# A change to a kernel

A Trainium2 kernel in raw Bass. Each change is traced through the code before it is run; then its result is given, and at the end why.

## The inputs

From the reference program:

~~~python
kernel_name = 'mk_flamingo_gated_d1_seqx_r8_37eb9a'
~~~

The reference program's inputs, by name, type and shape:

~~~text
x: float32 [8, 100, 128]
ctx_512: float32 [8, 1444, 64]
g_xattn: float32 [1]
g_ffn: float32 [1]
L0_xattn_Wq: float32 [128, 1024]
L0_xattn_Wk: float32 [64, 1024]
L0_xattn_Wv: float32 [64, 1024]
L0_xattn_Wo: float32 [1024, 128]
L0_xattn_bo: float32 [128]
L0_ffn_w_gate: float32 [352, 128]
L0_ffn_w_up: float32 [352, 128]
L0_ffn_w_down: float32 [128, 352]
~~~

## The kernel

This version passes the check below. Parts that the changes do not touch are left out, as marked.

~~~python
from contextlib import ExitStack
import concourse.bass as bass
from concourse import mybir
F32 = mybir.dt.float32
F32R = mybir.dt.float32r
I32 = mybir.dt.int32
ALU = mybir.AluOpType
ACT = mybir.ActivationFunctionType
AX = mybir.AxisListType
B, N, D = 8, 100, 128
M, C = 1444, 64
H = 16
INNER = H * C
F = 352
BLOCK = 16
HG = H // 2
ROWS = HG * N
HALF = ROWS // 2
GROUPS = 2 * B
CHUNKS = 12
PFULL = M // CHUNKS
EXTRA = M - PFULL * CHUNKS
CROWS = [PFULL + (c < EXTRA) for c in range(CHUNKS)]
COFF = [sum(CROWS[:c]) for c in range(CHUNKS + 1)]
TILES, TROWS = 7, 116
TSIZE = [min(TROWS, ROWS - t * TROWS) for t in range(TILES)]
MAXC = [0, 482, 964, M]
PROBS = 6
SLOTS = 2 * CHUNKS
SCORE_BANKS, RING_BANKS = 2, 4
SUM_V = [0, 3, 9, 10, 11]
SUM_P = [1, 2, 4, 5, 6, 7, 8]
ADDS_V, ADDS_P = len(SUM_V), len(SUM_P) - 1
LAST_SUM_V, LAST_SUM_P = [0, 3, 6, 9, 10, 11], [1, 2, 4, 5, 7, 8]
assert all(CROWS[c] == CROWS[0] for c in SUM_V[:2] + SUM_P[:2] + LAST_SUM_V[:2] + LAST_SUM_P[:2])
EPS = 1e-5
EXPONENT = 0x7F800000
HALF_BIT = 0x00400000
FT = [128, 128, 96]
WALL = 3 * D + 3 * D + F
LINKS = 9
MAX_SLOTS = {1: 1, 2: 1, 4: 1, 5: 2, 7: 3, 8: 2, 10: 2, 11: 2, 12: 1, 13: 2, 14: 1, 15: 1, 16: 1, 17: 1}
FFN_SLOTS = {2: ('zT', 0), 4: ('gate', 0), 6: ('up', 0), 19: ('hT', 0), 20: ('hT', 1), 22: ('down', 0)}
W_SLOTS = {slot: ("wT", i) for i, slot in enumerate(FFN_SLOTS)}
POST_SLOTS = {6: ('sum', 0), 8: ('proj', 0), 10: ('proj', 1)}
CTX_SLOTS = {14: ('ctx', 0), 15: ('ctx', 1), 18: ('ctx', 2)}
XT_SLOT = 20
MAX_TILES_SLOT = 17
SHIFT_SLOT = 20
LN2_SLOTS = [12, 13, 17]
Z_SLOTS = [19, 19, 20, 21, 21, 21, 22, 22, 22]
SIGMOID_SLOTS = [5, 6]
H_SLOTS = [7, 8, 9, 10, 11, 12, 13, 14, 16]
ADD_LAG, LAST_ADD_SLOT = 3, 0
def ring_keys(g, slot):
# ... lines 56 to 59 left out
    if g % 2 and slot in FFN_SLOTS:
        keys += [(FFN_SLOTS if g >= 3 else W_SLOTS)[slot]]
    if g % 2 == 0 and g + 2 < GROUPS and slot in CTX_SLOTS:
        keys += [CTX_SLOTS[slot]]
# ... lines 64 to 67 left out
    if pre and slot in MAX_SLOTS:
        done = sum(n for s, n in MAX_SLOTS.items() if s < slot)
        keys += [("max", u) for u in range(done, done + MAX_SLOTS[slot])]
    if pre and slot == SHIFT_SLOT:
        keys += [("shift", 0)]
    return keys
START = [("wkT", 0), ("wqT", 0), ("xT", 0), ("A", 0), ("ctx", 0), ("q", 0), ("ctx", 1)]
BETWEEN = {1: ('ctx', 2), 4: ('wqT', 1), 7: ('A', 1), 9: ('wvT', 0), 13: ('vo', 0), 14: ('vo', 1), 16: ('vo', 2), 20: ('vo', 3)}
for _u in range(3 * TILES):
    START += ([BETWEEN[_u]] if _u in BETWEEN else []) + [("max", _u)]
START += [("shift", 0)]
FINISH = [("proj", 0), ("proj", 1), ("sum", 0), ("zT", 0), ("gate", 0), ("up", 0), ("hT", 0), ("hT", 1), ("down", 0)]
def number_ring():
    index, n = {}, 0
    for key in START:
        index[(-1, key)] = n
        n += 1
    for g in range(GROUPS):
        for slot in range(SLOTS):
            for key in ring_keys(g, slot):
                index[(g, key)] = n
                n += 1
    for key in FINISH:
        index[(GROUPS, key)] = n
        n += 1
    return index
RING = number_ring()
RING_PER_LOOP = RING[(6, ("q", 0))] - RING[(2, ("q", 0))]
# ... lines 96 to 101 left out
class Turn:
    def __init__(self, g, p=0):
        self.g, self.p = g, p
    def count(self, per_group, plus):
        return per_group * self.g + plus + (4 * per_group) * self.p
    def batch(self, ahead=0):
        return self.g // 2 + ahead + 2 * self.p
    def parity(self, ahead=0):
        return (self.g // 2 + ahead) % 2
    def fills(self, ahead=0):
        return (self.g // 2 + ahead) // 2 + 1 + self.p
    def ring(self, key):
        i = RING[(self.g, key)]
        assert self.g >= 1 or isinstance(self.p, int)
        return i % RING_BANKS, i // RING_BANKS + 1 + (RING_PER_LOOP // RING_BANKS) * self.p
    def before(self):
        return Turn(self.g - 1, self.p)
def xattn_ffn(nc, x, ctx_in, g_xattn, g_ffn, Wq, Wk, Wv, Wo, bo, w_gate, w_up, w_down, out):
    with ExitStack() as es:
        def sb(name, shape, dt=F32):
            return es.enter_context(nc.sbuf_tensor(name, shape, dt))
        def sem(name):
            return es.enter_context(nc.semaphore(name))
        scores = es.enter_context(nc.psum_tensor("scores", [128, SCORE_BANKS, 512], F32))
        attn = es.enter_context(nc.psum_tensor("attn", [128, 2, 512], F32))
        ring = es.enter_context(nc.psum_tensor("ring", [128, RING_BANKS, 512], F32))
        ident = sb("ident", [128, 128])
        ones = sb("ones", [128, 2])
        minus_half = sb("minus_half", [128, 1])
        eps = sb("eps", [128, 1])
        unused = sb("unused", [128, 2])
        shift_mask = sb("shift_mask", [128, TILES, TROWS])
        tanh_x = sb("tanh_x", [128, 1])
        tanh_f = sb("tanh_f", [128, 1])
        bo_bc = sb("bo_bc", [128, D])
        wq = sb("wq", [128, INNER])
        wk = sb("wk", [C, INNER])
        wv = sb("wv", [C, INNER])
        wo = sb("wo", [128, HG, D])
        wqT = sb("wqT", [128, HG, D])
        wkT = sb("wkT", [128, HG, 2, C])
        wvT = sb("wvT", [128, HG, 2, C])
        a_all = sb("a_all", [128, H, C])
        vo = sb("vo", [128, H, D])
        w_raw = sb("w_raw", [128, WALL])
        w_fp4 = sb("w_fp4", [128, WALL])
        w_abs = sb("w_abs", [128, WALL])
        w_t = sb("w_t", [128, WALL])
        w_small = sb("w_small", [128, 2, WALL // BLOCK])
        gateT = sb("gateT", [128, F])
        upT = sb("upT", [128, F])
        downT = sb("downT", [128, 3, D])
        ctx_n = sb("ctx_n", [128, 2, CHUNKS, 2, C])
        k_hl = [sb(f"k_hl{i}", [128, M], F32R) for i in range(2)]
        k_h1 = [sb(f"k_h1{i}", [128, M], F32R) for i in range(2)]
# ... lines 157 to 159 left out
        maxes = sb("maxes", [128, TILES])
        probs = sb("probs", [128, PROBS, ROWS])
        acc_v = sb("acc_v", [128, 2, ROWS])
        acc_p = sb("acc_p", [128, 2, ROWS])
        attn_sb = sb("attn_sb", [128, ROWS])
        rsum = sb("rsum", [128, HG])
# ... lines 166 to 190 left out
        small_in = sem("small_in")
        x_loaded = [sem(f"x_loaded{i}") for i in range(2)]
        ctx_loaded = [sem(f"ctx_loaded{i}") for i in range(2)]
        consts_set = sem("consts_set")
        consts_v = sem("consts_v")
        gates_set = sem("gates_set")
        ring_full = [sem(f"ring_full{i}") for i in range(RING_BANKS)]
        ring_free = [sem(f"ring_free{i}") for i in range(RING_BANKS)]
        q_hi_done = sem("q_hi_done")
        k_hi_done = sem("k_hi_done")
        ctx_copied = sem("ctx_copied")
        max_done = sem("max_done")
        scores_full = sem("scores_full")
        probs_full = sem("probs_full")
        pv_done = sem("pv_done")
        attn_copied = sem("attn_copied")
        sum_v = sem("sum_v")
        sum_p = sem("sum_p")
        norm_done = sem("norm_done")
        head_done = sem("head_done")
        last_done = [sem(f"last_done{k}") for k in range(2)]
        ln1_stats = sem("ln1_stats")
        ln1_eps = sem("ln1_eps")
        ln1_rstd = sem("ln1_rstd")
        ln1_done = sem("ln1_done")
        res_done = sem("res_done")
        tbo_done = sem("tbo_done")
        ln2_stats = sem("ln2_stats")
        ln2_eps = sem("ln2_eps")
        ln2_rstd = sem("ln2_rstd")
        ln2_done = sem("ln2_done")
        wq4 = sem("wq4")
        zq4 = sem("zq4")
        hq4 = sem("hq4")
        sigmoid_done = sem("sigmoid_done")
        hid_done = sem("hid_done")
        stored = [sem(f"stored{i}") for i in range(2)]
        block = es.enter_context(nc.Block())
        def wait_reads(engine, *uses, own=None):
            last = {}
            for t, key in uses:
                bank, n = t.ring(key)
                if bank != own and (bank not in last or RING[(t.g, key)] > last[bank][0]):
                    last[bank] = (RING[(t.g, key)], n)
            for bank, (_, n) in last.items():
                engine.wait_ge(ring_free[bank], n)
        def chunks_of(g):
            return (LAST_SUM_V, LAST_SUM_P) if g == GROUPS - 1 else (SUM_V, SUM_P)
        def own_adds(t, which):
            own = len(chunks_of(t.g - 1)[which]) - 1
            return t.count((ADDS_V, ADDS_P)[which], own - (ADDS_V, ADDS_P)[which])
        def added(t, c, back=0):
            by_v, by_p = chunks_of(t.g - back)
            own, per, done = (by_v, ADDS_V, sum_v) if c in by_v else (by_p, ADDS_P, sum_p)
            return done, t.count(per, max(own.index(c), 1) - per * back)
        def all_groups(engine, group, finish):
            for g in (0, 1):
                group(Turn(g))
            with engine.Fori(0, (GROUPS - 4) // 4) as p:
                for g in (2, 3, 4, 5):
                    group(Turn(g, p))
            for g in (GROUPS - 2, GROUPS - 1):
                group(Turn(g))
            finish(Turn(GROUPS))
        def fp4(engine, link, src, dst, mag, step, small, rows, links, base):
            n = src.shape[1] // BLOCK
            blocks = lambda a: a.rearrange("p (n k) -> p n k", k=BLOCK)
            scale, inv = small[0:rows, 0, 0:n], small[0:rows, 1, 0:n]
            wide = lambda a: a.rearrange("p (n o) -> p n o", o=1).to_broadcast([rows, n, BLOCK])
            if link > 0:
                engine.wait_ge(links, base + link)
            if link == 0:
                op = engine.tensor_reduce(scale, blocks(src), AX.X, ALU.max, apply_absolute_value=True)
            elif link == 1:
                op = engine.tensor_scalar(scale, scale, 1.0 / 6.0, 1e-12, ALU.mult, ALU.max)
            elif link == 2:
                op = engine.reciprocal(inv, scale)
# ... lines 268 to 271 left out
            elif link == 5:
                op = engine.tensor_scalar(step, step, 1.5, 2.0 ** 22, ALU.max, ALU.mult)
            elif link == 6:
                op = engine.scalar_tensor_tensor(out=mag, in0=mag, scalar=1.0 - 2.0 ** -24, in1=step, op0=ALU.mult, op1=ALU.add)
            elif link == 7:
                op = engine.tensor_tensor(mag, mag, step, ALU.subtract)
            else:
                op = engine.tensor_tensor(blocks(dst), blocks(mag), wide(scale), ALU.mult)
            op.then_inc(links, 1)
        def weights_fp4(engine, link):
            if link == 0:
                engine.wait_ge(ffn_in, 80)
            fp4(engine, link, w_raw[:, :], w_fp4[:, :], w_abs[:, :], w_t[:, :], w_small, 128, wq4, 0)
        def swiglu(engine, t, step):
            if step == 0:
                wait_reads(engine, (t, ("gate", 0)))
                engine.tensor_tensor(e_gate[0:N, :], e_gate[0:N, :], ones[0:N, 0:1].to_broadcast([N, F]), ALU.add).then_inc(hid_done, 1)
            elif step == 1:
                wait_reads(engine, (t, ("up", 0)))
                engine.tensor_tensor(hid[0:N, :], gate[0:N, :], up[0:N, :], ALU.mult).then_inc(hid_done, 1)
            else:
                engine.wait_ge(hid_done, 3 * t.batch() - 1)
                engine.wait_ge(sigmoid_done, 2 * t.batch())
                engine.tensor_tensor(hid[0:N, :], hid[0:N, :], e_gate[0:N, :], ALU.mult).then_inc(hid_done, 1)
        @block.sync
        def _(sp):
            def load_ctx(b, par):
                for i in range(2):
                    sp.dma_start(ctx_n[0:PFULL, par, :, i, :], ctx_in[b, 0:PFULL * CHUNKS, :].rearrange("(p c) d -> p c d", c=CHUNKS)).then_inc(ctx_loaded[par], 16)
                    sp.dma_start(ctx_n[PFULL:PFULL + 1, par, 0:EXTRA, i, :], ctx_in[b, PFULL * CHUNKS:M, :].rearrange("(p c) d -> p c d", c=EXTRA)).then_inc(ctx_loaded[par], 16)
            def load_x(b, par):
                sp.dma_start(x_in[0:N, par, :], x[b, :, :]).then_inc(x_loaded[par], 16)
            sp.dma_start(wk[:, :], Wk).then_inc(wk_in, 16)
            sp.dma_start(wq[:, :], Wq).then_inc(wq_in, 16)
            load_x(0, 0)
            load_ctx(0, 0)
            sp.dma_start(tanh_x[:, :], g_xattn.partition_broadcast(128)).then_inc(small_in, 16)
            sp.dma_start(tanh_f[:, :], g_ffn.partition_broadcast(128)).then_inc(small_in, 16)
            sp.dma_start(bo_bc[:, :], bo.partition_broadcast(128)).then_inc(small_in, 16)
            sp.dma_start(wv[:, :], Wv).then_inc(wvo_in, 16)
            sp.dma_start(wo[:, :, :], Wo.rearrange("(j p) n -> p j n", p=128)).then_inc(wvo_in, 16)
            sp.wait_ge(consts_v, 3)
            for i, w in enumerate((w_gate, w_up)):
                at = w_raw[:, i * 3 * D:(i + 1) * 3 * D].rearrange("p (k n) -> p k n", k=3)
                sp.dma_start(at[:, 0:2, :], w[0:256, :].rearrange("(k p) n -> p k n", p=128)).then_inc(ffn_in, 16)
                sp.dma_start(at[0:FT[2], 2, :], w[256:F, :]).then_inc(ffn_in, 16)
            sp.dma_start(w_raw[:, 6 * D:], w_down).then_inc(ffn_in, 16)
            def store(t):
                b, par = t.batch(-1), t.parity(-1)
                wait_reads(sp, (t, ("down", 0)))
                sp.dma_start(out[b, :, :], y_out[0:N, par, :]).then_inc(stored[par], 16)
            def group(t):
                if t.g % 2 == 0 and t.g + 2 < GROUPS:
                    if t.g >= 2:
                        sp.wait_ge(res_done, t.batch())
                        sp.wait_ge(ln1_done, t.batch())
                    load_x(t.batch(1), t.parity(1))
                    if t.g >= 2:
                        sp.wait_ge(pv_done, t.count(12, 0))
                    load_ctx(t.batch(1), t.parity(1))
                if t.g % 2 and t.g >= 3:
                    store(t)
            def finish(t):
                store(t)
                for par in range(2):
                    sp.wait_ge(stored[par], 16 * (B // 2 + 1))
            all_groups(sp, group, finish)
        @block.gpsimd
        def _(pool):
            pool.memset(ident[:, :], 0.0).then_inc(consts_set, 1)
            pool.memset(ones[:, :], 1.0).then_inc(consts_set, 1)
            pool.memset(minus_half[:, :], -0.5).then_inc(consts_set, 1)
            pool.memset(eps[:, :], EPS).then_inc(consts_set, 1)
            pool.wait_ge(consts_set, 4)
            pool.affine_select(out=ident[:, :], in_=ident[:, :], compare_op=ALU.not_equal, fill=1.0, base=0,
                               pattern=[[-1, 128]], channel_multiplier=1).then_inc(consts_set, 1)
            def rstd_of(stat, which, stats_sem, count, eps_sem, rstd_sem, done):
                pool.wait_ge(stats_sem, count)
                pool.tensor_tensor(stat[0:N, 7:8], stat[0:N, 7:8], eps[0:N, :], ALU.add).then_inc(eps_sem, 1)
                pool.wait_ge(eps_sem, done)
                pool.tensor_tensor(rstd[0:N, which:which + 1], stat[0:N, 7:8], minus_half[0:N, :], ALU.pow).then_inc(rstd_sem, 1)
            def add_heads(t, step):
                if step == 0:
                    wait_reads(pool, (t, ("proj", 0)), (t, ("proj", 1)))
                else:
                    pool.wait_ge(head_done, t.count(4, step - 4))
                if step < 3:
                    n = 4 >> step
                    pool.tensor_tensor(head_out[0:N, 0:n, :], head_out[0:N, 0:n, :], head_out[0:N, n:2 * n, :], ALU.add).then_inc(head_done, 1)
                else:
                    par = (t.g - 1) // 2 % 2
                    old = x_res if t.g % 2 else y
                    pool.tensor_tensor(y[0:N, par, :], old[0:N, par, :], head_out[0:N, 0, :], ALU.add).then_inc(head_done, 1)
            def residual(b, par, fills):
                pool.wait_ge(x_loaded[par], 16 * fills)
                pool.tensor_tensor(x_res[0:N, par, :], x_in[0:N, par, :], bo_bc[0:N, :], ALU.add).then_inc(res_done, 1)
            rstd_of(stats[:, 0, :], 0, ln1_stats, 2, ln1_eps, ln1_rstd, 1)
            pool.memset(shift_mask[:, :, :], 0.0).then_inc(consts_set, 1)
            pool.wait_ge(consts_set, 6)
            pool.affine_select(out=shift_mask[:, :, :], in_=shift_mask[:, :, :], compare_op=ALU.not_equal, fill=-1.0,
                               base=-C, pattern=[[-1, TILES], [0, TROWS]], channel_multiplier=1).then_inc(consts_set, 1)
            pool.wait_ge(consts_set, 7)
            for par in range(2):
                pool.memset(k_h1[par][C:C + TILES, :].bitcast(F32), 1.0).then_inc(consts_set, 1)
            pool.wait_ge(consts_set, 9)
            for par in range(2):
                pool.memset(y_out[:, par, :], 0.0).then_inc(stored[par], 16)
            pool.wait_ge(gates_set, 2)
            pool.tensor_tensor(bo_bc[:, :], bo_bc[:, :], tanh_x[:, 0:1].to_broadcast([128, D]), ALU.mult).then_inc(tbo_done, 1)
            pool.wait_ge(tbo_done, 1)
            residual(0, 0, 1)
            def add(t, c):
                own = chunks_of(t.g)[1]
                i, r = own.index(c), CROWS[c]
                pool.wait_ge(probs_full, t.count(SLOTS, 2 * c + 2))
                if i == 1:
                    if t.g >= 2:
                        pool.wait_ge(sum_v, t.count(ADDS_V, -ADDS_V))
                    left = probs[0:r, own[0], :]
                else:
                    pool.wait_ge(sum_p, t.count(ADDS_P, i - 1))
                    left = acc_p[0:r, t.g % 2, :]
                pool.tensor_tensor(acc_p[0:r, t.g % 2, :], left, probs[0:r, c % PROBS, :], ALU.add).then_inc(sum_p, 1)
            def group(t):
                for c in range(CHUNKS):
                    if c == 2 and t.g % 2 == 0 and t.g + 2 < GROUPS:
                        rstd_of(stats[:, 0, :], 0, ln1_stats, 2 * t.batch(2), ln1_eps, ln1_rstd, t.batch(2))
                        residual(t.batch(1), t.parity(1), t.fills(1))
                    if c == 7 and t.g % 2 == 0 and t.g >= 2:
                        rstd_of(stats[:, 1, :], 1, ln2_stats, 2 * t.batch(), ln2_eps, ln2_rstd, t.batch())
                    if t.g % 2 and t.g >= 3 and c in (1, 2, 4):
                        swiglu(pool, t, (1, 2, 4).index(c))
                    if t.g == 0 and c in (4, 9):
                        weights_fp4(pool, 3 if c == 4 else 7)
                    if c == 5 and t.g >= 1:
                        for step in range(4):
                            add_heads(t, step)
                    if c in chunks_of(t.g)[1][1:]:
                        add(t, c)
            def finish(t):
                rstd_of(stats[:, 1, :], 1, ln2_stats, 2 * t.batch(), ln2_eps, ln2_rstd, t.batch())
            all_groups(pool, group, finish)
        @block.scalar
        def _(act):
            def ring_use(t, key):
                kind, k = key
                if kind not in ("wqT", "wkT", "wvT", "A", "vo", "wT", "q", "ctx", "xT", "zT", "proj", "gate", "up", "hT"):
                    return
                if key == ("wqT", 0) or kind == "proj" and t.g == GROUPS:
                    return
                bank, n = t.ring(key)
                src, free = ring[:, bank, :], ring_free[bank]
# ... lines 424 to 440 left out
                elif kind == "wT":
# ... lines 442 to 445 left out
                    elif k == 5:
                        act.activation(upT[:, 256:F], src[:, 256:F], ACT.Copy).then_inc(free, 1)
                    else:
                        rows = FT[k - 2]
                        act.activation(downT[0:rows, k - 2, :], src[0:rows, 0:D], ACT.Copy).then_inc(free, 1)
# ... lines 451 to 467 left out
                elif kind == "proj":
                    if k == 0:
                        wait_reads(act, (t, ("sum", 0)))
                        if t.g >= 2:
                            act.wait_ge(head_done, t.count(4, -4))
                    for i in range(4):
                        h = 4 * k + i
# ... lines 475 to 497 left out
            def copy_attn(t, k):
                act.wait_ge(pv_done, t.count(12, k - 1))
                act.activation(attn_sb[:, k * HALF:(k + 1) * HALF], attn[:, k, 0:HALF], ACT.Copy).then_inc(attn_copied, 1)
            def exps(t, slot):
                c, k = slot // 2, slot % 2
                r = CROWS[c]
                act.wait_ge(scores_full, t.count(SLOTS, slot + 1))
                old = c - PROBS
                if t.g > 0 or old >= 0:
                    back = old < 0
                    act.wait_ge(pv_done, t.count(12, old // 2 * 2 + k + 1))
                    if k == 0:
                        act.wait_ge(*added(t, old % CHUNKS, back))
                act.activation(probs[0:r, c % PROBS, k * HALF:(k + 1) * HALF], scores[0:r, slot % SCORE_BANKS, 0:HALF],
                               ACT.Exp).then_inc(probs_full, 1)
            def group(t):
                for slot in range(SLOTS):
                    exps(t, slot)
                    if t.g >= 1 and slot in (1, 3):
                        copy_attn(t, slot // 2)
                    for key in ring_keys(t.g, slot):
                        ring_use(t, key)
            def finish(t):
                copy_attn(t, 0)
                copy_attn(t, 1)
                for key in FINISH:
                    ring_use(t, key)
            all_groups(act, group, finish)
        @block.tensor
        def _(pe):
            pe.wait_ge(consts_set, 5)
            def ring_use(t, key):
                kind, k = key
# ... lines 531 to 538 left out
                elif kind in ("wkT", "wvT"):
                    if kind == "wvT":
                        pe.wait_ge(wvo_in, 32)
                    else:
                        pe.wait_ge(wk_in, 16)
                    w = wk if kind == "wkT" else wv
                    for j in range(HG):
                        mm = pe.transpose(dst[:, j * C:(j + 1) * C], w[:, j * 128:(j + 1) * 128], ident[0:C, 0:C])
                elif kind == "A":
                    wait_reads(pe, (t, ("wqT", k)), (t, ("wkT", 0)), own=bank)
                    for i in range(4):
                        j = 4 * k + i
                        mm = pe.matmul(dst[:, i * 128:(i + 1) * 128], wqT[:, j, :], wkT[:, j, :, :].rearrange("p r c -> p (r c)"), start=True, stop=True)
                elif kind == "vo":
                    wait_reads(pe, (t, ("wvT", 0)), own=bank)
                    r = k % 2
                    for i in range(4):
                        j = 4 * (k // 2) + i
                        mm = pe.matmul(dst[:, i * D:(i + 1) * D], wvT[64 * r:64 * r + C, j, :, :].rearrange("p i c -> p (i c)"), wo[64 * r:64 * r + C, j, :], start=True, stop=True)
                elif kind == "wT":
                    pe.wait_ge(wq4, LINKS)
                    if k in (0, 1, 5):
                        first = 0 if k == 0 else 3
                        for i in {0: (0, 1, 2), 1: (0, 1), 5: (2,)}[k]:
                            mm = pe.transpose(dst[:, i * 128:i * 128 + FT[i]], w_fp4[0:FT[i], (first + i) * D:(first + i + 1) * D], ident[0:FT[i], 0:FT[i]])
                    else:
                        i = k - 2
                        mm = pe.transpose(dst[0:FT[i], 0:D], w_fp4[:, 6 * D + 128 * i:6 * D + 128 * i + FT[i]], ident[:, :])
                elif kind == "q":
                    if t.g % 2:
                        if t.g < 0:
                            wait_reads(pe, (t, ("xT", 0)), (t, ("A", 0)), own=bank)
                        else:
                            wait_reads(pe, (t.before(), ("xT", 0)), own=bank)
                    if t.g == 0:
                        wait_reads(pe, (t.before(), ("A", 1)), own=bank)
                    par = (t.g + 1) // 2 % 2
                    for i in range(HG // 2):
# ... lines 577 to 585 left out
                elif kind == "xT":
                    pe.wait_ge(ln1_done, 1 if t.g < 0 else t.batch(2))
                    mm = pe.transpose(dst[:, 0:N], x_hat[0:N, :], ident[0:N, 0:N])
                elif kind == "max":
                    tile, part = k // 3, k % 3
                    if k in (0, 9):
                        pe.wait_ge(q_hi_done, t.count(4, 6 + 2 * (k > 0)))
                    if t.g < 0 and k < 3:
                        wait_reads(pe, (t, ("ctx", k)), own=bank)
                    if t.g > 0 and t.g % 2 and k == 0:
                        wait_reads(pe, *[(t.before(), ("ctx", used)) for used in range(3)], own=bank)
                    par = (t.g + 1) // 2 % 2
                    rows, a, b = TSIZE[tile], MAXC[part], MAXC[part + 1]
                    mm = pe.matmul(dst[0:rows, 0:b - a], q_hh[:, (t.g + 1) % 2, tile * TROWS:tile * TROWS + rows], k_hl[par][:, a:b], start=True, stop=True)
                elif kind == "shift":
                    pe.wait_ge(max_done, t.count(1, 2))
                    mm = pe.matmul(dst[C:C + TILES, 0:TROWS], maxes[0:TROWS, :], ident[0:TROWS, 0:TROWS], start=True, stop=True)
                elif kind == "sum":
                    pe.wait_ge(sum_v, own_adds(t, 0) + 1)
                    for h in range(HG):
                        mm = pe.matmul(dst[0:N, h:h + 1], acc_v[0:CROWS[0], (t.g + 1) % 2, h * N:(h + 1) * N], ones[0:CROWS[0], 0:1], start=True, stop=True)
                elif kind == "proj":
                    pe.wait_ge(attn_copied, t.count(2, k - 1))
                    if k == 0 and t.g == 1:
                        wait_reads(pe, *[(Turn(-1), ("vo", part)) for part in range(4)], own=bank)
                    for i in range(4):
                        h = 4 * k + i
                        mm = pe.matmul(dst[0:N, i * D:(i + 1) * D], attn_sb[:, h * N:(h + 1) * N], vo[:, HG * ((t.g + 1) % 2) + 2 * i + k, :], start=True, stop=True)
                elif kind == "zT":
                    pe.wait_ge(zq4, LINKS * t.batch())
                    mm = pe.transpose(dst[:, 0:N], z_fp4[0:N, :], ident[0:N, 0:N])
                elif kind in ("gate", "up"):
                    wait_reads(pe, (t, ("zT", 0)), own=bank)
                    mm = pe.matmul(dst[0:N, 0:F], zT[:, :], (gateT if kind == "gate" else upT)[:, :], start=True, stop=True)
                elif kind == "hT":
                    pe.wait_ge(hq4, LINKS * t.batch())
                    for i in (0, 1) if k == 0 else (2,):
                        mm = pe.transpose(dst[0:FT[i], (i % 2) * N:(i % 2 + 1) * N], h_fp4[0:N, 128 * i:128 * i + FT[i]], ident[0:N, 0:N])
                elif kind == "down":
                    wait_reads(pe, (t, ("hT", 0)), (t, ("hT", 1)), own=bank)
                    for i in range(3):
                        mm = pe.matmul(dst[0:N, 0:D], hT[0:FT[i], i, :], downT[0:FT[i], i, :], start=(i == 0), stop=(i == 2))
# ... lines 628 to 630 left out
            def score_slot(t, slot):
                c, k = slot // 2, slot % 2
                par, half, r, a = t.parity(), t.g % 2, CROWS[c], COFF[c]
                if t.g > 0 or slot >= SCORE_BANKS:
                    pe.wait_ge(probs_full, t.count(SLOTS, slot + 1 - SCORE_BANKS))
                if slot == 0:
                    wait_reads(pe, *[(t.before(), key) for key in (("q", 0), ("shift", 0))])
                    if t.g == 0:
                        pe.wait_ge(ctx_copied, 1)
                        pe.wait_ge(consts_set, 9)
                cols = slice(k * HALF, (k + 1) * HALF)
                dst = scores[0:r, slot % SCORE_BANKS, 0:HALF]
                pe.matmul(dst, k_hl[par][:, a:a + r], q_hh[:, half, cols], start=True, stop=False)
                pe.matmul(dst, k_h1[par][0:C + TILES, a:a + r], q_ls[0:C + TILES, half, cols], start=False, stop=True).then_inc(scores_full, 1)
            def attn_pair(t, i, back):
                j, k = i // 2, i % 2
                par = (t.g - back) // 2 % 2
                pe.wait_ge(probs_full, t.count(SLOTS, 4 * j + 3 + k - SLOTS * back))
                if j == 0 and t.g >= 1:
                    pe.wait_ge(attn_copied, t.count(2, k - 1))
                for i in (1, 0):
                    c = 2 * j + i
                    r = CROWS[c]
                    mm = pe.matmul(attn[64 * i:64 * i + C, k, 0:HALF], ctx_n[0:r, par, c, 0, :], probs[0:r, c % PROBS, k * HALF:(k + 1) * HALF],
                                   start=(j == 0), stop=(j == CHUNKS // 2 - 1))
                mm.then_inc(pv_done, 1)
            def group(t):
                for slot in range(SLOTS):
                    score_slot(t, slot)
                    for key in ring_keys(t.g, slot):
                        ring_use(t, key)
                    if slot % 2 == 0:
                        i = slot // 2 - 2
                        if i >= 0:
                            attn_pair(t, i, 0)
                        elif t.g >= 1:
                            attn_pair(t, i + CHUNKS, 1)
            def finish(t):
                for i in (CHUNKS - 2, CHUNKS - 1):
                    attn_pair(t, i, 1)
                for key in FINISH:
                    ring_use(t, key)
            all_groups(pe, group, finish)
        @block.vector
        def _(dve):
            w3 = w_raw[:, 0:6 * D].rearrange("p (w k n) -> p w k n", w=2, k=3)
            dve.memset(unused[:, :], 0.0).then_inc(consts_v, 1)
            dve.memset(wkT[:, :, :, :], 0.0).then_inc(consts_v, 1)
            dve.memset(w3[FT[2]:128, :, 2, :], 0.0).then_inc(consts_v, 1)
            dve.memset(max3[:, TILES - 1, :], 0.0).then_inc(consts_v, 1)
            def z_fp4_link(t, link):
                if link == 0:
                    dve.wait_ge(ln2_done, t.batch())
                fp4(dve, link, z[0:N, :], z_fp4[0:N, :], f_abs[0:N, 0:D], f_t[0:N, 0:D], f_small, N, zq4, LINKS * t.batch(-1))
            def h_fp4_link(t, link):
                if link == 0:
                    dve.wait_ge(hid_done, 3 * t.batch())
                fp4(dve, link, hid[0:N, :], h_fp4[0:N, :], f_abs[0:N, :], f_t[0:N, :], f_small, N, hq4, LINKS * t.batch(-1))
            def last_heads(t):
                par = t.parity(-1)
                wait_reads(dve, (t, ("sum", 0)))
                for i in range(4):
                    for k in range(2):
                        bank, n = t.ring(("proj", k))
                        h = 4 * k + i
                        if i == 0:
                            dve.wait_ge(ring_full[bank], n)
                        else:
                            dve.wait_ge(last_done[k], i)
                        part = ring[0:N, bank, i * D:(i + 1) * D]
                        if i == 0 and k == 1:
                            op = dve.tensor_scalar(head_out[0:N, 0, :], part, rsum[0:N, h:h + 1], None, ALU.mult)
                        else:
                            chain = (y[0:N, par, :], head_out[0:N, 0, :])[k]
                            op = dve.scalar_tensor_tensor(out=chain, in0=part, scalar=rsum[0:N, h:h + 1], in1=chain, op0=ALU.mult, op1=ALU.add)
                        op.then_inc(last_done[k] if i < 3 else ring_free[bank], 1)
                wait_reads(dve, (t, ("proj", 0)), (t, ("proj", 1)))
                dve.tensor_tensor(y[0:N, par, :], y[0:N, par, :], head_out[0:N, 0, :], ALU.add).then_inc(head_done, 4)
            def sigmoid(t, half):
                if half == 0:
                    dve.wait_ge(hid_done, 3 * t.batch() - 2)
                cols = slice(half * F // 2, (half + 1) * F // 2)
                dve.reciprocal(e_gate[0:N, cols], e_gate[0:N, cols]).then_inc(sigmoid_done, 1)
            def ln_stats(step, src, stat, done, before):
                if step == 0:
                    dve.bn_stats(stat[0:N, 0:6], src).then_inc(done, 1)
                else:
                    dve.wait_ge(done, before + 1)
                    dve.memset(unused[0:1, 0:1], 0.0)
                    dve.bn_aggr(stat[0:N, 6:8], stat[0:N, 0:6]).then_inc(done, 1)
            def ln_apply(src, dst, stat, which, done):
                dve.tensor_scalar(dst, src, stat[0:N, 6:7], rstd[0:N, which:which + 1], ALU.subtract, ALU.mult).then_inc(done, 1)
            def ring_use(t, key):
                kind, k = key
                if kind not in ("q", "ctx", "max", "shift", "sum", "down") and key != ("wqT", 0):
                    return
                bank, n = t.ring(key)
                src, free = ring[:, bank, :], ring_free[bank]
# ... lines 729 to 731 left out
                elif kind == "q":
                    half = (t.g + 1) % 2
                    for r in range(2):
                        rows, cols = slice(64 * r, 64 * r + C), slice(r * HALF, (r + 1) * HALF)
                        dve.wait_ge(q_hi_done, t.count(4, 4 + 2 * r + 2))
                        op = dve.tensor_tensor(q_ls[0:C, half, cols], src[rows, 0:HALF], q_hh[rows, half, cols].bitcast(F32), ALU.subtract)
                    op.then_inc(free, 1)
                elif kind == "ctx":
# ... lines 740 to 742 left out
                    dve.tensor_tensor(k_hl[par][C:128, a:b], src[C:128, 0:b - a], k_hl[par][C:128, a:b].bitcast(F32), ALU.subtract).then_inc(free, 1)
                elif kind == "max":
                    tile, part = k // 3, k % 3
                    rows = TSIZE[tile]
                    dve.tensor_reduce(max3[0:rows, tile, part:part + 1], src[0:rows, 0:MAXC[part + 1] - MAXC[part]], AX.X, ALU.max).then_inc(free, 1)
                elif kind == "shift":
                    dve.tensor_tensor(q_ls[C:C + TILES, (t.g + 1) % 2, :].rearrange("p (k n) -> p k n", k=TILES), shift_mask[C:C + TILES, :, :],
                                      src[C:C + TILES, 0:TROWS].rearrange("p (o n) -> p o n", o=1).to_broadcast([TILES, TILES, TROWS]), ALU.mult).then_inc(free, 1)
                elif kind == "sum":
                    dve.reciprocal(rsum[0:N, :], src[0:N, 0:HG]).then_inc(norm_done, 1)
                    dve.wait_ge(norm_done, t.count(1, 0))
                    dve.tensor_scalar(rsum[0:N, :], rsum[0:N, :], tanh_x[0:N, :], None, ALU.mult).then_inc(free, 1)
                elif kind == "down":
                    par = t.parity(-1)
                    dve.wait_ge(stored[par], 16 * t.fills(-1))
                    dve.scalar_tensor_tensor(out=y_out[0:N, par, :], in0=src[0:N, 0:D], scalar=tanh_f[0:N, :], in1=y[0:N, par, :],
                                             op0=ALU.mult, op1=ALU.add).then_inc(free, 1)
            def add(t, c):
                i, r = chunks_of(t.g)[0].index(c), CROWS[c]
                dve.wait_ge(probs_full, t.count(SLOTS, 2 * c + 2))
                if i == 1:
                    left = probs[0:r, SUM_V[0], :]
                else:
                    dve.wait_ge(sum_v, t.count(ADDS_V, i - 1))
                    left = acc_v[0:r, t.g % 2, :]
                dve.tensor_tensor(acc_v[0:r, t.g % 2, :], left, probs[0:r, c % PROBS, :], ALU.add).then_inc(sum_v, 1)
            def add_last(t):
                r, par = CROWS[0], (t.g + 1) % 2
                dve.wait_ge(sum_p, own_adds(t, 1))
                dve.wait_ge(sum_v, own_adds(t, 0))
                dve.tensor_tensor(acc_v[0:r, par, :], acc_v[0:r, par, :], acc_p[0:r, par, :], ALU.add).then_inc(sum_v, 1)
            def max_tiles(t):
                wait_reads(dve, (t, ("max", 19)), (t, ("max", 20)))
                dve.tensor_reduce(maxes[0:TROWS, :], max3[0:TROWS, :, :], AX.X, ALU.max).then_inc(max_done, 1)
            def ln1(t, step):
                par = t.parity(1)
                if step < 2:
                    if step == 0:
                        dve.wait_ge(x_loaded[par], 16 * t.fills(1))
                    ln_stats(step, x_in[0:N, par, :], stats[:, 0, :], ln1_stats, 2 * t.batch(1))
                else:
                    dve.wait_ge(ln1_rstd, t.batch(2))
                    ln_apply(x_in[0:N, par, :], x_hat[0:N, :], stats[:, 0, :], 0, ln1_done)
            def ln2(t, step):
                b = t.batch(-1)
                par = t.parity(-1)
                if step < 2:
                    if step == 0:
                        dve.wait_ge(head_done, t.count(4, 0))
                    ln_stats(step, y[0:N, par, :], stats[:, 1, :], ln2_stats, 2 * b)
                else:
                    dve.wait_ge(ln2_rstd, t.batch())
                    ln_apply(y[0:N, par, :], z[0:N, :], stats[:, 1, :], 1, ln2_done)
# ... lines 796 to 801 left out
            for key in START:
                if key[0] == "shift":
                    max_tiles(Turn(-1))
                    dve.wait_ge(consts_set, 7)
                ring_use(Turn(-1), key)
            dve.wait_ge(gates_set, 2)
            def group(t):
                even = t.g % 2 == 0
                for slot in range(SLOTS):
                    for key in ring_keys(t.g, slot):
                        ring_use(t, key)
                    if slot == MAX_TILES_SLOT and t.g + 1 < GROUPS:
                        max_tiles(t)
                    c = (slot - ADD_LAG) // 2
                    if (slot - ADD_LAG) % 2 == 0 and c in chunks_of(t.g)[0][1:]:
                        add(t, c)
                    if t.g >= 1 and slot == LAST_ADD_SLOT:
                        add(t.before(), CHUNKS - 1)
                    if t.g >= 1 and slot == LAST_ADD_SLOT + 1:
                        add_last(t)
                    if even and t.g + 2 < GROUPS and slot in (1, 2, 8):
                        ln1(t, (1, 2, 8).index(slot))
                    if even and t.g >= 2:
                        if slot in LN2_SLOTS:
                            ln2(t, LN2_SLOTS.index(slot))
                        for link in [i for i in range(LINKS) if Z_SLOTS[i] == slot]:
                            z_fp4_link(t, link)
                    if not even and t.g >= 3:
                        if slot in SIGMOID_SLOTS:
                            sigmoid(t, SIGMOID_SLOTS.index(slot))
                        if slot in H_SLOTS:
                            h_fp4_link(t, H_SLOTS.index(slot))
                    if t.g == 0 and slot in (3, 4, 5, 11, 12, 14, 22):
                        weights_fp4(dve, {3: 0, 4: 1, 5: 2, 11: 4, 12: 5, 14: 6, 22: 8}[slot])
# ... lines 836 to 858 left out
_INS = ["x", "ctx_512", "g_xattn", "g_ffn", "L0_xattn_Wq", "L0_xattn_Wk", "L0_xattn_Wv", "L0_xattn_Wo", "L0_xattn_bo",
        "L0_ffn_w_gate", "L0_ffn_w_up", "L0_ffn_w_down"]
def kernel(**inputs):
# ... lines 862 to 866 left out
    for name in _INS:
        a = np.ascontiguousarray(inputs[name])
        arrays[f"in_{name}"] = a
        args.append(nc.dram_tensor(f"in_{name}", a.shape, mybir.dt.from_np(a.dtype), kind="ExternalInput").ap())
    args.append(nc.dram_tensor("out", (B, N, D), F32, kind="ExternalOutput").ap())
# ... lines 872 to 875 left out
~~~

## The check

Each version is built for the chip and then run in the instruction-level simulator with its race detector on. The run must end, and the outputs must be finite and agree with the reference within bounds. A version can fail by a data race, a semaphore race, a deadlock, NaN or inf, wrong values, a read of memory that it has not written, or a refusal by the build. The simulator fills memory that was never written with NaN and refuses most reads of bytes that still belong to an earlier tile. The race detector takes semaphore waits and drains, with what follows from them, as order. Queue order serves between TensorE's matmuls and transposes, except in the row-tile case below; on another engine it does not order a compute instruction's write after an earlier compute instruction's read, whatever the distance. It also counts as data races, when nothing orders them, two engines on one PSUM bank and 32-partition quadrant, reads included; two matmuls from different row tiles of one tiling mode into one bank and quadrant; and two Pool instructions in which different Q7 cores both read or both write the same 16 partitions, the cores being counted from each operand's start partition. A wait on an engine's compute instruction covers its earlier compute instructions. Most reads of SBUF or PSUM bytes last written under another tensor's name are refused, padding included.

## Change 1, to the kernel above

~~~diff
--- before.py
+++ after.py
@@ -30,9 +30,10 @@
 SCORE_BANKS, RING_BANKS = 2, 4
 SUM_V = [0, 3, 9, 10, 11]
 SUM_P = [1, 2, 4, 5, 6, 7, 8]
-ADDS_V, ADDS_P = len(SUM_V), len(SUM_P) - 1
-LAST_SUM_V, LAST_SUM_P = [0, 3, 6, 9, 10, 11], [1, 2, 4, 5, 7, 8]
+ADDS_V, ADDS_P = len(SUM_V), 1
+LAST_SUM_V, LAST_SUM_P = [0, 3, 6, 8, 9, 10, 11], [1, 2, 4, 5, 7]
 assert all(CROWS[c] == CROWS[0] for c in SUM_V[:2] + SUM_P[:2] + LAST_SUM_V[:2] + LAST_SUM_P[:2])
+DMA_ADDS = len(SUM_P) - 2
 EPS = 1e-5
 EXPONENT = 0x7F800000
 HALF_BIT = 0x00400000
@@ -206,6 +207,7 @@
         attn_copied = sem("attn_copied")
         sum_v = sem("sum_v")
         sum_p = sem("sum_p")
+        sum_d = sem("sum_d")
         norm_done = sem("norm_done")
         head_done = sem("head_done")
         last_done = [sem(f"last_done{k}") for k in range(2)]
@@ -236,13 +238,17 @@
                 engine.wait_ge(ring_free[bank], n)
         def chunks_of(g):
             return (LAST_SUM_V, LAST_SUM_P) if g == GROUPS - 1 else (SUM_V, SUM_P)
-        def own_adds(t, which):
-            own = len(chunks_of(t.g - 1)[which]) - 1
-            return t.count((ADDS_V, ADDS_P)[which], own - (ADDS_V, ADDS_P)[which])
+        def own_adds(t):
+            return t.count(ADDS_V, len(chunks_of(t.g - 1)[0]) - 1 - ADDS_V)
+        def dma_adds(t, n, back=0):
+            return t.count(16 * DMA_ADDS, 16 * (n - DMA_ADDS * back))
         def added(t, c, back=0):
             by_v, by_p = chunks_of(t.g - back)
-            own, per, done = (by_v, ADDS_V, sum_v) if c in by_v else (by_p, ADDS_P, sum_p)
-            return done, t.count(per, max(own.index(c), 1) - per * back)
+            if c in by_v:
+                return sum_v, t.count(ADDS_V, max(by_v.index(c), 1) - ADDS_V * back)
+            if c in by_p[:2]:
+                return sum_p, t.count(ADDS_P, 1 - ADDS_P * back)
+            return sum_d, dma_adds(t, by_p.index(c) - 1, back)
         def all_groups(engine, group, finish):
             for g in (0, 1):
                 group(Turn(g))
@@ -387,11 +393,16 @@
                 if i == 1:
                     if t.g >= 2:
                         pool.wait_ge(sum_v, t.count(ADDS_V, -ADDS_V))
-                    left = probs[0:r, own[0], :]
+                    pool.tensor_tensor(acc_p[0:r, t.g % 2, :], probs[0:r, own[0], :], probs[0:r, c % PROBS, :], ALU.add).then_inc(sum_p, 1)
                 else:
-                    pool.wait_ge(sum_p, t.count(ADDS_P, i - 1))
-                    left = acc_p[0:r, t.g % 2, :]
-                pool.tensor_tensor(acc_p[0:r, t.g % 2, :], left, probs[0:r, c % PROBS, :], ALU.add).then_inc(sum_p, 1)
+                    if i == 2:
+                        pool.wait_ge(sum_p, t.count(ADDS_P, 1))
+                        if t.g >= 1:
+                            pool.wait_ge(sum_d, dma_adds(t, 0))
+                    else:
+                        pool.wait_ge(sum_d, dma_adds(t, i - 2))
+                    pool.wait_ge(consts_set, 5)
+                    pool.dma_start(acc_p[0:r, t.g % 2, :], probs[0:r, c % PROBS, :], accum_op=ALU.add).then_inc(sum_d, 16)
             def group(t):
                 for c in range(CHUNKS):
                     if c == 2 and t.g % 2 == 0 and t.g + 2 < GROUPS:
@@ -601,7 +612,7 @@
                     pe.wait_ge(max_done, t.count(1, 2))
                     mm = pe.matmul(dst[C:C + TILES, 0:TROWS], maxes[0:TROWS, :], ident[0:TROWS, 0:TROWS], start=True, stop=True)
                 elif kind == "sum":
-                    pe.wait_ge(sum_v, own_adds(t, 0) + 1)
+                    pe.wait_ge(sum_v, own_adds(t) + 1)
                     for h in range(HG):
                         mm = pe.matmul(dst[0:N, h:h + 1], acc_v[0:CROWS[0], (t.g + 1) % 2, h * N:(h + 1) * N], ones[0:CROWS[0], 0:1], start=True, stop=True)
                 elif kind == "proj":
@@ -768,8 +779,8 @@
                 dve.tensor_tensor(acc_v[0:r, t.g % 2, :], left, probs[0:r, c % PROBS, :], ALU.add).then_inc(sum_v, 1)
             def add_last(t):
                 r, par = CROWS[0], (t.g + 1) % 2
-                dve.wait_ge(sum_p, own_adds(t, 1))
-                dve.wait_ge(sum_v, own_adds(t, 0))
+                dve.wait_ge(sum_d, dma_adds(t, len(chunks_of(t.g - 1)[1]) - 2, 1))
+                dve.wait_ge(sum_v, own_adds(t))
                 dve.tensor_tensor(acc_v[0:r, par, :], acc_v[0:r, par, :], acc_p[0:r, par, :], ALU.add).then_inc(sum_v, 1)
             def max_tiles(t):
                 wait_reads(dve, (t, ("max", 19)), (t, ("max", 20)))
~~~

### Trace

1. The diff, hunk by hunk.
 - Constants: `ADDS_P` goes from 6 to 1. `LAST_SUM_V` gains chunk 8 and `LAST_SUM_P` loses it. `DMA_ADDS = len(SUM_P) - 2` = 5.
 - A new semaphore, `sum_d`.
 - Helpers: `own_adds` loses its `which` argument, `dma_adds` is new, and `added` returns one of three semaphores.
 - Pool `add`: the first add stays a `tensor_tensor` (`sum_p` +1). Later ones become `pool.dma_start(acc_p..., probs..., accum_op=ALU.add)` with `sum_d` +16.
 - PE `sum`: same wait through the new `own_adds` signature.
 - DVE `add_last`: its wait on `sum_p` becomes one on `sum_d`.

2. Chunk cover. Groups 0 to 14 use V = 0,3,9,10,11 and P = 1,2,4,5,6,7,8, twelve chunks in all. Group 15 uses V = 0,3,6,8,9,10,11 and P = 1,2,4,5,7, again twelve. `CROWS` is 121 for chunks 0 to 3 and 120 after. The assert looks only at the first two of each list, all 121. First adds cover 121 rows; DMAs on chunks 4 to 8 cover 120, so row 120 keeps its first sum, as it should.

3. `sum_v` counts. A normal group makes 4 adds plus `add_last`, which is 5 = `ADDS_V`. `own_adds(t)` = 5g + (5-1) - 5 = 5(g-1)+4. For `finish`, g = 16: 80 + 6 - 5 = 81 = 75 + 6, matching six adds from seven chunks. PE waits for 82, the value after `add_last`. Chunk 8 enters DVE at slot 19, since (19-3)//2 = 8 with an even difference, after chunk 6 at slot 15 and before chunk 9 at slot 21. Within `add`, `i` is 2,3,4,5,6 for 6,8,9,10,11, so each wait `t.count(ADDS_V, i - 1)` names the preceding add. Chunk 11 of group 15 falls in DVE's `finish`, which is left out.

4. `sum_p` counts. One increment per group makes g+1 after group g. The DMA at i = 2 waits `t.count(ADDS_P, 1)` = g+1, plus 4p in the loop. Middle trip g=3, p=1 is real group 7: 3+1+4 = 8, correct. `added` returns the same value for chunks 1 and 2.

5. `sum_d` counts. Group 0: chunk 4 (i=2) has no earlier DMA; chunk 5 (i=3) waits `dma_adds(t, 1)` = 16; chunks 6, 7, 8 wait 32, 48, 64; the total is 80. Group 1, i=2 waits 80. Real group 7 starts from 80*3 + 320 = 560 = 7*80. Group 15 starts at 1200 and issues three, ending at 1248. `add_last` in `finish` waits 80*16 + 16*(3-5) = 1248. In a normal group it waits 80g + 16*(5-5) = 80g, everything of group g-1.

6. Can partial completions of two DMAs meet one `sum_d` wait? The Trainium skill's DMA page warns that engines post the sixteen increments independently and two transfers in flight on one semaphore can satisfy a wait early. Here each DMA after the first is preceded by a Pool wait for the full count of the one before, across groups too through `if t.g >= 1`. Only one is ever in flight, and every wait is a multiple of 16. No ambiguous wait exists.

7. Can an accumulate lose an update? It reads and rewrites `acc_p[0:r, t.g % 2, :]`. Accumulates are serial by step 6. The first Pool write is covered by `pool.wait_ge(sum_p, t.count(ADDS_P, 1))` before the DMA at i = 2; later DMAs follow that one. Each destination element is named once: 120 partitions, 800 contiguous floats.

8. Is `acc_p` rewritten too early? Group g's first add waits `sum_v` 5g-5 for g >= 2. That count is reached by `add_last` for group g-2, run at slot 1 of group g-1. That `add_last` itself waited for all DMAs of group g-2, so both its read and their writes precede the new write. Group 2 waits 5: four adds of group 0 and its `add_last`.

9. Does `add_last` still see the Pool `tensor_tensor`, now that it no longer waits on `sum_p`? Row 120 is written only there. The chain is `sum_p` increment, Pool wait, DMA issue, `sum_d` increment, DVE wait. The order follows from the semaphores, and the check accepts what follows from waits.

10. `probs` slots: is the DMA's source ready and kept? Before issue Pool waits `probs_full` 24g + 2c + 2, both halves of chunk c. For reuse, ACT waits `added` at k == 0, ahead of both halves. Same group, c=6..11: old 0 and 3 use `sum_v` 1; old 1 and 2 use `sum_p`; old 4 and 5 use n = 1 and 2, i.e. `sum_d` 80g+16 and 80g+32, just the DMAs of chunks 4 and 5. Next group, c=0,1,2: old is 6, 7, 8 of group g-1, with n = 3, 4, 5 and values 80g-32, 80g-16, 80g. For c=3..5 old is 9..11 on `sum_v` at 5g-3, 5g-2, 5g-1. In group 15 the back look uses `chunks_of(14)`, the normal lists. No reader is left uncovered.

11. Could the longer chain close a cycle? ACT at c=2 of group g needs DMA 5 of group g-1. Pool issues that at c=8 of group g-1, needing `probs_full` for chunk 8 of that group and DMA 4. Pool's earlier work there (`add_heads` at c=5, `rstd_of` at c=7) depends on ring reads, on `head_done` and on DVE statistics from slots up to 13 of group g-1. None waits for group g. DVE's `add_last` at slot 1 of g waits on the same finished DMAs. In group 15, DVE's chunk 8 at slot 19 waits on exps of slots 16 and 17, which need chunk 2's `sum_p` and PV pairs, not DVE work from slot 19 on. The graph only points backwards.

12. Is the operand legal? The Trainium skill places per-element accumulate on GpSimd-issued DMA only, and treats accumulation into SBUF as real. The issuer is Pool, both sides are F32 in SBUF, partitions sit in dim 0, and no cast occurs. A row is 3200 bytes. The descriptor rings live in an SBUF carveout; the setup of the core object is in left-out lines of `kernel`, so any change to it is not visible.

13. `pool.wait_ge(consts_set, 5)` before each DMA: Pool waited for 9 on the same semaphore at startup and no printed line clears it. It always passes at once and orders nothing new.

14. Leftover names: `left` is gone from both branches of Pool `add`, and `own` is still defined. Printed calls of `own_adds` all use one argument. Left-out lines of DVE's `finish` could hold another call; nothing printed shows one.

15. Weighing: counts, ordering and cover all close. The riskiest new access is the accumulating DMA on `acc_p` beside `add_last` and the first add two groups later; `dve.wait_ge(sum_d, dma_adds(t, len(chunks_of(t.g - 1)[1]) - 2, 1))` together with Pool's `sum_v` wait closes it. The remaining doubt is the builder's acceptance of the SBUF-to-SBUF accumulate. The forecast is that the version passes.

Verdict before the run: it passes the check (chance of passing: 80 in 100).

### Result

The version failed with a data race.

~~~text
RaceCondition: Single-core race (core 0)
READ(y) without proper synchronization with prior op WRITE(y) which is Pool instruction #230, but this READ is only synchronized with Pool instructions through #229.
Prior Instruction I-679 :  PL TensorTensor wait:S[head_done]>=59 out=[dt.float32@y_set+128:[[256, 100], [1, 128]]] in=[dt.float32@x_res_set+128:[[256, 100], [1, 128]], dt.float32@head_out_set:[[1024, 100], [1, 128]]] op=AluOpType.add  update:S[head_done]++1
Current Instruction I-5243 : DVE TensorScalarPtr wait:S[ring_full3]>=126 out=[dt.float32@y_set+128:[[256, 100], [1, 128]]] in=[dt.float32@ring_set+1536:[[2048, 100], [1, 128]], dt.float32@rsum_set:[[8, 100], [1, 1]], dt.float32@y_set+128:[[256, 100], [1, 128]]] op0=AluOpType.mult reverse0=False op1=AluOpType.add reverse1=False apply_transpose=False is_tensor_scalar_addr=False is_scalar_tensor_tensor=True is_tensor_tensor_scan=False negate_second_output=False  update:S[last_done0]++1
~~~

## Trying a fix

The message pairs Pool's TensorTensor I-679, write #230, with DVE's read I-5243. I-679 waits `head_done` 59 = 4*15 + 3 - 4, so it is step 3 of `add_heads` in group 15, writing `y` parity 1 and raising `head_done` to 60. I-5243 is the first `scalar_tensor_tensor` of `last_heads`, which never waits on `head_done`. Before, `add_last` waited for the final `sum_p`, from a Pool add issued after step 3, and this covered #230. Change 1 replaced it by `sum_d`: of Pool's earlier compute, a DMA's completion carries only what Pool had waited for or drained before issue, hence #229. DVE needs `head_done` 60 before touching `y` or overwriting `head_out`, which step 3 reads. Waiting at the top of `last_heads` covers both. Other printed consumers of Pool results wait on those results' own semaphores.

~~~diff
--- before.py
+++ after.py
@@ -700,4 +700,5 @@
             def last_heads(t):
                 par = t.parity(-1)
+                dve.wait_ge(head_done, t.count(4, -4))
                 wait_reads(dve, (t, ("sum", 0)))
                 for i in range(4):
~~~

At `Turn(GROUPS)` the wait is 64 - 4 = 60, exactly the count after step 3 of group 15, and DVE adds its own 4 only afterwards. Pool reaches 60 without needing DVE's `finish`, so no cycle appears. Pool's reuse of `x_res` still follows its self-wait on `ln1_eps`. What remains is a second ordering that the old `sum_p` wait supplied in a left-out line, or a fault in the accumulating DMAs shown only later; passing is more likely. Chance of passing: 86 in 100.

The patched version passed the check.

The pass confirms the missing `head_done` order; the patched version was not run on a chip. The patch cures the fault, adds no order beyond the reads and writes of `last_heads`, and gives up no part of the change. The try's "Other printed consumers of Pool results wait on those results' own semaphores" is false: `add_last` reads `acc_p` without a `sum_p` wait and is ordered through the DMA's `sum_d`.

## Why change 1 failed

The check's rule decides the case: a wait on an engine's compute instruction covers its earlier compute instructions. `dve.wait_ge(sum_p, own_adds(t, 1))` asked in `finish` for 96 + 5 - 6 = 95, the increment of Pool's chunk 8 add, which stood after `add_heads`. The remaining `sum_p` increment comes at c == 2, before it.

On a chip, not run: the Trainium skill says consecutive Pool instructions are no barrier between Q7 cores, yet two DMAs and `add_last` come between. Harm is unclear.

The trace in hindsight. No step visited `last_heads`, whose body is printed. Step 9 asked about the lost `sum_p` wait only for `acc_p`: "Does `add_last` still see the Pool `tensor_tensor`, now that it no longer waits on `sum_p`?" It did not ask what else that wait guarded. Listing what Pool issues between its c == 2 add and its last add of group 15 gives `if c == 5 and t.g >= 1:` with the `add_heads` steps, whose results the ending reads. In the loop `ln2` waits `head_done` for `y`; the ending leaned on `sum_p`.

Step 11 passed by `add_heads` looking only for cycles. Step 15's "counts, ordering and cover all close" was therefore false, and its doubt about the builder accepting the accumulate was misplaced: the patched version passes with those DMAs unchanged. The counts in steps 3 to 5, 8 and 10 hold on recounting.

To carry over. When a compute instruction's increment is replaced by a DMA's completion, list every earlier instruction of the issuing engine that the old wait covered, and find for each later access that relied on it, a read or an overwrite, an order that the remaining waits still give, the ending of the kernel included.
